# A change to a kernel

A Trainium2 kernel in raw Bass. Each change is traced through the code before it is run; then its result is given, and at the end why.

## The inputs

From the reference program:

~~~python
kernel_name = 'mk_gnn_preln_d2_gnn_r64_96c50f'
~~~

The reference program's inputs, by name, type and shape:

~~~text
x: float32 [50000, 128]
src: int32 [12500]
dst: int32 [12500]
edge_attr_128: float32 [12500, 128]
edge_weight1: float32 [12500, 1]
L0_gnn_W_in: float32 [128, 128]
L0_gnn_b_in: float32 [128]
L0_gnn_Wq: float32 [2, 128, 128]
L0_gnn_bq: float32 [2, 128]
L0_gnn_Wk: float32 [2, 128, 128]
L0_gnn_bk: float32 [2, 128]
L0_gnn_Wv: float32 [2, 128, 128]
L0_gnn_bv: float32 [2, 128]
L0_gnn_We: float32 [2, 1, 128]
L0_gnn_Wskip: float32 [2, 128, 128]
L0_gnn_bskip: float32 [2, 128]
L0_gnn_Wbeta: float32 [2, 384, 1]
L0_gnn_bn_gamma: float32 [2, 128]
L0_gnn_bn_beta: float32 [2, 128]
L1_gnn_u: float32 [64, 128]
L1_gnn_W1a: float32 [256, 256]
L1_gnn_b1a: float32 [256]
L1_gnn_W1b: float32 [256, 128]
L1_gnn_b1b: float32 [128]
L1_gnn_W2a: float32 [384, 256]
L1_gnn_b2a: float32 [256]
L1_gnn_W2b: float32 [256, 128]
L1_gnn_b2b: float32 [128]
~~~

## The kernel

This version passes the check below. Parts that the changes do not touch are left out, as marked.

~~~python
from collections import namedtuple
from contextlib import ExitStack, contextmanager
import concourse.bass as bass
from concourse import mybir
ALU = mybir.AluOpType
ACT = mybir.ActivationFunctionType
F32 = mybir.dt.float32
I32 = mybir.dt.int32
NODES, EDGES, D, HEADS, LAYERS = 50000, 12500, 128, 4, 2
HD = D // HEADS
TILE, TILES = 125, 4
CH = TILE * TILES
NCHUNK, ECHUNK = NODES // CH, EDGES // CH
# ... lines 14 to 21 left out
def made(k):
    return k + AHEAD + 1
def pipeline(eng, n, unroll, stages, peel=0):
    head = max(lag for lag, _ in stages) + peel
    turns = (n - head) // unroll
    def peeled(t):
        for lag, stage in stages:
            if 0 <= t - lag < n:
                stage(t - lag, (t - lag) % unroll, (t - lag) // unroll)
    for t in range(head):
        peeled(t)
    with eng.Fori(0, turns) as i:
        for s in range(unroll):
            for lag, stage in stages:
                d = head + s - lag
                stage(unroll * i + d, d % unroll, i + d // unroll)
    for t in range(head + unroll * turns, n + head - peel):
        peeled(t)
@contextmanager
def phase(nc, name, also=()):
# ... lines 42 to 50 left out
    with ExitStack() as ctx:
        yield Group(
            sb=lambda n, s, d=F32: ctx.enter_context(nc.sbuf_tensor(f"{name}_{n}", s, d)),
            ps=lambda n, s=(128, 512): ctx.enter_context(nc.psum_tensor(f"{name}_{n}", list(s), F32)),
            stage=lambda n: sem(n, AHEAD),
            count=lambda n: sem(n),
            loaded=lambda n, u: [sem(f"{n}{s}") for s in range(u)],
            stored=lambda n, u: [sem(f"{n}{s}", 16) for s in range(u)],
# ... lines 59 to 62 left out
def hold(sp, seen, sem, value):
    sp.wait_ge(sem, value)
    sp.sem_inc(seen, 1)
def rows_of(table, row0):
    return table[bass.ds(row0, CH), :].rearrange("(p j) f -> p (j f)", j=TILES)
def cols_of(table, col0, n=CH):
    return table[:, bass.ds(col0, n)]
# ... lines 70 to 78 left out
def flat(buf, q):
    return buf[:, q].rearrange("p j f -> p (j f)")
def tile_cols(t, j, ordered):
    return t[:, j:CH:TILES] if ordered else t[:, j * TILE:(j + 1) * TILE]
def by_tile(ps):
    return ps[:, 0:CH].rearrange("f (j p) -> f j p", j=TILES)
def in_order(t, ordered):
    return t.rearrange("f (p j) -> f j p", j=TILES) if ordered else t.rearrange("f (j p) -> f j p", j=TILES)
def prepare(nc, a, w, scratch, early):
    with phase(nc, "prep") as ph, nc.Block() as block:
        loaded, ones_made, pool_made = ph.count("loaded"), ph.count("ones_made"), ph.count("pool_made")
# ... lines 90 to 106 left out
        def _(sp):
            def load(dst, src):
# ... lines 109 to 130 left out
        def _(act):
            def load(dst, src):
# ... lines 133 to 202 left out
        def _(pe):
            pe.wait_ge(loaded, all_loaded)
            pe.wait_ge(ones_made, 8)
            for l in range(LAYERS):
                last = pe.transpose(ps[:, l * D:(l + 1) * D], w.Wskip[:, l], w.ident[:])
# ... lines 208 to 212 left out
            for h in range(2):
                last = pe.matmul(psg[:, 300 + h:301 + h], w2u[:, h * 128:(h + 1) * 128], ucol[:], start=True, stop=True)
            last.then_inc(pe_made, 1)
def norm_stats(dve, x, st, stats_made):
    for j in range(x.shape[1]):
        last = dve.bn_stats(st[:, j], x[:, j])
    last.then_inc(stats_made, 1)
def norm_aggr(dve, st, mv, stats_seen, aggr_made):
    dve.sem_inc(stats_seen, 1)
    for j in range(st.shape[1]):
        last = dve.bn_aggr(mv[:, j], st[:, j])
# ... lines 224 to 226 left out
def norm_relu(act, xn, x, rstd, nb, sem):
    for j in range(x.shape[1]):
        last = act.activation(xn[:, j], x[:, j], ACT.Relu, bias=nb[:, j:j + 1], scale=rstd[:, j:j + 1])
    last.then_inc(sem, 1)
def to_T(pe, ps, rows, ident, sem):
    for j in range(TILES):
        last = pe.transpose(ps[:, j * TILE:(j + 1) * TILE], rows[:, j], ident[0:TILE, 0:TILE])
    last.then_inc(sem, 1)
def to_rows(pe, ps, t, ident, ordered, sem):
    for j in range(TILES):
        last = pe.transpose(ps[0:TILE, j * D:(j + 1) * D], tile_cols(t, j, ordered), ident[:])
    last.then_inc(sem, 1)
def first_layer_in(nc, a, w, scratch, early):
    U, X, DST, SRC, BY_ACT = 6, 18, 4, 5, (0, 2)
    chunks = NCHUNK + 2 * ECHUNK
    rounds = chunks // U
    with phase(nc, "first", (early.written, early.flagged)) as ph:
        index = ph.sb("index", [TILE, 2, 2, TILES], I32)
        x = ph.sb("x", [TILE, X, TILES, D])
        xn = ph.sb("xn", [TILE, 2, TILES, D])
        st = ph.sb("st", [TILE, 2, TILES, 6])
        mv = ph.sb("mv", [TILE, 2, U * TILES, 2])
        rstd, nb = (ph.sb(n, [TILE, 2, U * TILES]) for n in ("rstd", "nb"))
        ve, half_bits, guess_bits = ph.sb("ve", [TILE, U * TILES]), ph.sb("half_bits", [TILE, U * TILES], I32), ph.sb("guess_bits", [TILE, U * TILES], I32)
        root, part = ph.sb("root", [TILE, 2, U * TILES]), ph.sb("part", [TILE, 2, U * TILES])
        h0, sig = ph.sb("h0", [128, 2, CH]), ph.sb("sig", [128, 2, CH])
        h1, y = ph.sb("h1", [128, U, CH]), ph.sb("y", [128, U, CH])
        cont, ywn = ph.sb("cont", [128, 2, CH]), ph.sb("ywn", [128, CH])
        psT, psW, psX, psZ = ([ph.ps(f"{n}{s}") for s in range(2)] for n in ("psT", "psW", "psX", "psZ"))
        x_loaded = ph.loaded("x_loaded", X)
# ... lines 257 to 277 left out
        with nc.Block() as block:
            @block.sync
            def _(sp):
                ph.start(sp)
                def load(k):
# ... lines 283 to 285 left out
                def load_index(k):
# ... lines 287 to 324 left out
            def _(pool):
                def fetch(k):
# ... lines 327 to 329 left out
                    end, half = (q - 2) // 2, q % 2
# ... lines 331 to 341 left out
            def _(dve):
# ... lines 343 to 348 left out
                def stats(k):
# ... lines 350 to 352 left out
                def aggr(k):
# ... lines 354 to 363 left out
                def newton(i):
                    def step(k):
                        if k % U != U - 1:
                            return
                        s = k // U % 2
                        guess = root[:, i - 1] if i else guess_bits[:].bitcast(F32)
                        after(dve.tensor_tensor(part[:, 0], ve[:], guess, ALU.mult))
                        after(dve.scalar_tensor_tensor(out=part[:, 1], in0=part[:, 0], scalar=-0.5, in1=guess, op0=ALU.mult, op1=ALU.mult))
                        if i == 2:
                            dve.wait_ge(m.xn, made(k - 2 * U))
                        after(dve.scalar_tensor_tensor(out=rstd[:, s] if i == 2 else root[:, i], in0=part[:, 1], scalar=1.5, in1=guess,
                                                       op0=ALU.add, op1=ALU.mult))
                        if i == 2:
                            dve.scalar_tensor_tensor(out=nb[:, s], in0=mv[:, s, :, 0], scalar=-1.0, in1=rstd[:, s],
                                                     op0=ALU.mult, op1=ALU.mult).then_inc(m.nb, 1)
# ... lines 379 to 397 left out
                def ystats(k):
# ... lines 399 to 414 left out
            def _(pe):
                def turn(k):
# ... lines 417 to 433 left out
            def _(act):
                def make_xn(k):
# ... lines 436 to 498 left out
def dense_second(nc, a, w, scratch):
    U = 8
    with phase(nc, "second") as ph:
# ... lines 502 to 506 left out
        sig = ph.sb("sig", [128, 2, CH])
# ... lines 508 to 523 left out
        def edges(stage, unit=4):
            def step(k, q, r):
                if q % unit == 0:
                    stage(2 * r + q // unit, q // unit, r)
            return step
        with nc.Block() as block:
            @block.sync
            def _(sp):
                ph.start(sp)
                sp.dma_start(src[:], a["src"].rearrange("(p t) -> p t", t=NCHUNK)).then_inc(src_loaded, 16)
                def load(t, q, r):
# ... lines 535 to 606 left out
            def _(dve):
# ... lines 608 to 624 left out
                def ystats(k, q, r):
                    dve.wait_ge(m.y, made(k))
                    dve.bn_stats(w.ystats[:, bass.ds(k * 6, 6)], y[:, q]).then_inc(m.ystats, 1)
                def spread(c, s, r):
# ... lines 629 to 656 left out
            def _(pe):
                def turn(k, q, r):
# ... lines 659 to 674 left out
def dense_last(nc, a, w, scratch, out):
    U = 8
    with phase(nc, "last") as ph:
# ... lines 678 to 683 left out
        xn = ph.sb("xn", [TILE, 2, TILES, D])
# ... lines 685 to 687 left out
        rstd = ph.sb("rstd", [TILE, 4, TILES])
        nb = ph.sb("nb", [TILE, 4, TILES])
        g = ph.sb("g", [128, 2, CH])
        hid = ph.sb("hid", [128, 4, 2, CH])
        o = ph.sb("o", [TILE, U, TILES, D])
        psR = [ph.ps(f"psR{s}") for s in range(2)]
        psT, psE = ph.ps("psT"), ph.ps("psE")
        psH = [ph.ps(f"psH{h}") for h in range(2)]
        psO = [ph.ps(f"psO{s}") for s in range(2)]
        y_loaded, x_loaded = ph.loaded("y_loaded", 4), ph.loaded("x_loaded", 4)
# ... lines 698 to 706 left out
        def edges(stage, unit=4):
            def step(k, q, r):
                if q % unit == 0:
                    stage(2 * r + q // unit, q // unit, r)
            return step
        with nc.Block() as block:
            @block.sync
            def _(sp):
                ph.start(sp)
                def load(t, q, r):
                    hold(sp, ph.seen, m.bn, made(2 * t + 1 - U))
                    sp.dma_start(pair_cols(yin, q), cols_of(scratch.yT, t * 2 * CH, 2 * CH)).then_inc(y_loaded[q], 16)
# ... lines 719 to 731 left out
                def load_edges(c, s, r):
                    hold(sp, ph.seen, e.rows, made(c - 2))
                    sp.dma_start(eyn[:, s], cols_of(scratch.ydT, e_col(c))).then_inc(e_loaded[s], 16)
                    sp.dma_start(ehd[:, s], cols_of(scratch.hdT, e_col(c))).then_inc(e_loaded[s], 16)
                    sp.dma_start(flat(exd, s), rows_of(scratch.xd, e_col(c))).then_inc(e_loaded[s], 16)
# ... lines 737 to 740 left out
                for s in range(2):
                    sp.wait_ge(e_stored[s], 16 + 32 * len(range(s, ECHUNK, 2)))
# ... lines 743 to 746 left out
            def _(act):
                def bn(k, q, r):
                    act.wait_ge(y_loaded[q // 2], 16 * r + 16)
                    act.wait_ge(m.turned, made(k - 2))
                    act.activation(act1[:, q % 2], yin[:, q], ACT.Relu, bias=w.bn[:, 1:2], scale=w.bn[:, 0:1]).then_inc(m.bn, 1)
                def make_xn(k, q, r):
                    act.wait_ge(m.nb, made(k))
                    act.wait_ge(m.xT, made(k - 2))
                    norm_relu(act, xn[:, q % 2], x1[:, q], rstd[:, q % 4], nb[:, q % 4], m.xn)
                def make_g(k, q, r):
                    act.wait_ge(m.xT, made(k))
                    act.wait_ge(m.hidden, made(k - 2))
                    act.activation(g[:, q % 2], psT[:, 0:CH], ACT.Identity).then_inc(m.g, 1)
                def make_hid0(k, q, r):
                    act.wait_ge(m.hidden, made(k))
                    act.wait_ge(m.o_ps, made(k - 4))
                    act.activation(hid[:, q % 4, 0], psH[0][:, 0:CH], ACT.Relu, bias=w.b2u[:, 0:1]).then_inc(m.hid0, 1)
                def edges_bn(c, s, r):
                    act.wait_ge(e_loaded[s], 48 * r + 48)
                    act.wait_ge(e.h3, made(c - 2))
                    act.activation(eact[:, s], eyn[:, s], ACT.Relu, bias=w.bn[:, 1:2], scale=w.bn_neg[:]).then_inc(e.bn, 1)
                pipeline(act, NCHUNK, U, [(9, make_hid0), (7, make_g), (5, make_xn), (0, bn), (3, edges(edges_bn))])
            @block.gpsimd
            def _(pool):
                def add_h2(k, q, r):
                    pool.wait_ge(x_loaded[q // 2], 64 * r + 64)
                    pool.wait_ge(m.x1, made(k - 4))
                    pool.tensor_tensor(xh[:, q % 4], xin[:, q], hin[:, q], ALU.add).then_inc(m.xh, 1)
                def make_rstd(k, q, r):
                    pool.wait_ge(m.aggr, made(k))
                    pool.wait_ge(m.xn, made(k - 4))
                    pool.tensor_tensor(ve[:, q % 4], mv[:, q % 4, :, 1], w.eps[0:TILE, 0:TILES], ALU.add).then_inc(m.eps, 1)
                    pool.wait_ge(m.eps, made(k))
                    pool.tensor_tensor(rstd[:, q % 4], ve[:, q % 4], w.power[0:TILE, 0:TILES], ALU.pow).then_inc(m.rstd, 1)
                def add_bias(k, q, r):
# ... lines 782 to 786 left out
            def _(dve):
                def make_x1(k, q, r):
# ... lines 789 to 793 left out
                    dve.tensor_tensor(flat(x1, q), psR[q % 2][0:TILE], flat(xh, q % 4), ALU.add).then_inc(m.x1, 1)
                def stats(k, q, r):
                    dve.wait_ge(m.x1, made(k))
                    dve.wait_ge(m.aggr, made(k - 4))
                    norm_stats(dve, x1[:, q], st[:, q % 4], m.stats)
                def aggr(k, q, r):
                    dve.wait_ge(m.stats, made(k))
                    dve.wait_ge(m.xn, made(k - 4))
                    norm_aggr(dve, st[:, q % 4], mv[:, q % 4], m.seen, m.aggr)
                def bias(k, q, r):
                    dve.wait_ge(m.rstd, made(k))
                    dve.wait_ge(m.xn, made(k - 4))
                    norm_bias(dve, nb[:, q % 4], mv[:, q % 4], rstd[:, q % 4], m.nb)
                def make_hid1(k, q, r):
                    dve.wait_ge(m.hidden, made(k))
                    dve.wait_ge(m.o_ps, made(k - 4))
                    dve.tensor_scalar(hid[:, q % 4, 1], psH[1][:, 0:CH], w.b2u[:, 1:2], 0.0, ALU.add, ALU.max).then_inc(m.hid1, 1)
                def make_o(k, q, r):
# ... lines 812 to 815 left out
                    dve.tensor_tensor(flat(o, q), psO[q % 2][0:TILE], flat(x1b, q), ALU.add).then_inc(m.o, 1)
# ... lines 817 to 820 left out
                def edges_rows(c, s, r):
                    dve.wait_ge(e.turned, made(c))
                    dve.wait_ge(e_stored[s], 32 * r + 16)
                    dve.tensor_tensor(flat(erows, s), psE[0:TILE], flat(exd, s), ALU.add).then_inc(e.rows, 1)
                pipeline(dve, NCHUNK, U, [(4, edges(edges_h3)), (6, edges(edges_rows)), (9, make_hid1), (4, bias), (2, make_x1), (11, make_o), (2, stats), (2, aggr)])
            @block.tensor
            def _(pe):
                def turn(k, q, r):
                    pe.wait_ge(m.bn, made(k))
                    pe.wait_ge(m.x1, made(k - 2))
                    to_rows(pe, psR[q % 2], act1[:, q % 2], w.ident, False, m.turned)
                def turn_back(k, q, r):
                    pe.wait_ge(m.xn, made(k))
                    pe.wait_ge(m.g, made(k - 1))
                    to_T(pe, psT, xn[:, q % 2], w.ident, m.xT)
                def hidden(k, q, r):
                    pe.wait_ge(m.g, made(k))
                    pe.wait_ge(m.hid0, made(k - 1))
                    pe.wait_ge(m.hid1, made(k - 1))
                    for h in range(2):
                        last = pe.matmul(psH[h][:, 0:CH], w.W2a[:, 0, h * 128:(h + 1) * 128], g[:, q % 2], start=True, stop=True)
                    last.then_inc(m.hidden, 1)
                def output(k, q, r):
                    pe.wait_ge(m.hid0, made(k))
                    pe.wait_ge(m.hid1, made(k))
                    pe.wait_ge(m.o, made(k - 2))
                    for j in range(TILES):
                        for h in range(2):
                            last = pe.matmul(psO[q % 2][0:TILE, j * D:(j + 1) * D], tile_cols(hid[:, q % 4, h], j, False), w.W2b[:, h],
                                             start=(h == 0), stop=(h == 1))
                    last.then_inc(m.o_ps, 1)
                def turn_edges(c, s, r):
                    pe.wait_ge(e.h3, made(c))
                    pe.wait_ge(e.rows, made(c - 1))
                    to_rows(pe, psE, eh3[:, s], w.ident, True, e.turned)
                pipeline(pe, NCHUNK, U, [(5, edges(turn_edges)), (1, turn), (8, hidden), (6, turn_back), (10, output)])
def by_edge(t):
    return t.rearrange("f (p j) -> f j p", j=TILES)
# ... lines 859 to 870 left out
def steps(n, stages):
    for t in range(min(0, min(lag for lag, _ in stages)), n + max(lag for lag, _ in stages)):
        for lag, stage in stages:
            if 0 <= t - lag < n:
                stage(t - lag)
def weight_row(a, k):
    return a["edge_weight1"][k * CH:(k + 1) * CH, :].rearrange("e o -> o e")
def compact_flags(scratch):
    t = scratch.ct[0:1, 0:CH + 1]
    return bass.AP(t.tensor, t.offset, [[CH, ECHUNK], [1, CH + 1]])
# ... lines 881 to 884 left out
def attention(nc, a, w, scratch, l):
    U, C = 4, ECHUNK
    with phase(nc, f"att{l}") as ph:
        hd, hs = ph.sb("hd", [128, C, CH]), ph.sb("hs", [128, C, CH])
        ew = ph.sb("ew", [1, U, CH])
        qs, prod = ph.sb("qs", [128, 2, CH]), ph.sb("prod", [128, 2, CH])
        sel = ph.sb("sel", [128, C, 128])
# ... lines 892 to 895 left out
        fwd, bwd, run, ex, wt = (ph.sb(n, [128, CH]) for n in ("fwd", "bwd", "run", "ex", "wt"))
# ... lines 897 to 899 left out
        vs, pv = qs, prod
        ewb = run_cont[:, :, 0:CH]
        o, sig, dx = (ph.sb(n, [128, 2, CH]) for n in ("o", "sig", "dx"))
        yn = ph.sb("yn", [128, U, CH])
        kj = dx
        bank = [ph.ps(f"bank{i}") for i in range(8)]
        psQ, psK, psS, psT = bank[0:2], bank[2:4], bank[4], bank[5]
        psV, psB = bank[0:2], bank[2:4]
        psX, psZ = [bank[4], bank[6]], [bank[5], bank[7]]
        in_loaded, ew_loaded, ewb_loaded, cont_loaded = (ph.loaded(n, U) for n in ("in_loaded", "ew_loaded", "ewb_loaded", "cont_loaded"))
        win_loaded, made_first = ph.count("win_loaded"), ph.count("made_first")
        idx = ph.sb("idx", [TILE, C, TILES], I32)
        idx_loaded, moved = ph.loaded("idx_loaded", U), ph.loaded("moved", U)
        if l == 0:
# ... lines 914 to 921 stand in the diff
        loads = 32 if l == 0 else 16
        LAST = C - 1
        with nc.Block() as block:
            @block.sync
            def _(sp):
                ph.start(sp)
                sp.wait_ge(made_first, 1)
                for h in range(HEADS):
                    sp.dma_start(cont[32 * h:32 * h + C], compact_flags(scratch)).then_inc(win_loaded, 16)
                def load_index(k):
                    q = k % U
                    if k >= U:
                        hold(sp, ph.seen, idx_loaded[q], 16 * (k // U))
                    sp.dma_start(idx[:, k], index_slot(scratch.src_row if l else scratch.end_index, k * CH)).then_inc(idx_loaded[q], 16)
                def load(k):
                    q = k % U
                    if k >= U:
                        hold(sp, ph.seen, in_loaded[q], loads * (k // U))
# ... lines 940 to 945 stand in the diff
                    sp.dma_start(ewb[:, q], weight_row(a, k).to_broadcast([128, CH])).then_inc(ewb_loaded[q], 16)
                def load_weight(k):
                    q = k % U
                    hold(sp, ph.seen, m.v, made(k - U))
                    sp.dma_start(ew[:, q], weight_row(a, k)).then_inc(ew_loaded[q], 16)
                def load_cont(k):
                    q = k % U
                    hold(sp, ph.seen, m.yn, made(k - U))
                    if k < U:
                        hold(sp, ph.seen, m.kj, made(LAST))
                    sp.dma_start(run_cont[:, q], cont_window(scratch, k * CH)).then_inc(cont_loaded[q], 16)
                def store(k):
# ... lines 958 to 964 stand in the diff
                steps(C, [(0, load_weight), (0, load_cont), (4, store)])
# ... lines 966 to 971 stand in the diff
                    pe.wait_ge(moved[k % U], 16 * TILES * (k // U + 1))
                    pe.wait_ge(m.hs, made(k - 1))
                    to_T(pe, psT, rows[:, k % U], w.ident, m.xT)
                def query_key(k):
                    s = k % 2
                    pe.wait_ge(in_loaded[k % U], loads * (k // U + 1))
                    if l == 1:
                        pe.wait_ge(m.hs, made(k))
                    pe.wait_ge(m.qs, made(k - 2))
# ... lines 981 to 986 stand in the diff
                def value(k):
                    if k < 2:
                        pe.wait_ge(m.kj, made(LAST))
                        pe.wait_ge(m.qs, made(LAST))
                    pe.wait_ge(ew_loaded[k % U], 16 * (k // U + 1))
                    pe.wait_ge(m.vs, made(k - 2))
                    pe.matmul(psV[k % 2][:, 0:CH], w.Wv[:, l], hs[:, k], start=True, stop=False)
                    pe.matmul(psV[k % 2][:, 0:CH], w.We[:, l], ew[:, k % U], start=False, stop=True).then_inc(m.v, 1)
                def spread(k):
                    pe.wait_ge(m.weight, made(0))
                    pe.wait_ge(m.pv, made(k - 2))
                    pe.matmul(psB[k % 2][:, 0:CH], sel[:, k], wt[:], start=True, stop=True).then_inc(m.spread, 1)
                def skip(k):
                    pe.wait_ge(m.dx, made(k - 2))
                    pe.wait_ge(m.sig, made(k - 2))
                    pe.matmul(psX[k % 2][:, 0:CH], w.Wskip[:, l], hd[:, k], start=True, stop=True)
                    pe.matmul(psZ[k % 2][:, 0:CH], w.gate_h[:, l], hd[:, k], start=True, stop=False).then_inc(m.xz, 1)
# ... lines 1004 to 1010 stand in the diff
                pool.memset(cont[:], 0.0).then_inc(made_first, 1)
                if l == 0:
                    pool.iota(er[:], [[CH, C], [1, TILES], [0, MAPW]], base=NODES, channel_multiplier=TILES).then_inc(made_first, 1)
                    pool.wait_ge(made_first, 2)
                def fetch(k):
                    q = k % U
                    pool.wait_ge(idx_loaded[q], 16 * (k // U) + 16)
                    pool.wait_ge(m.xT, made(k - U))
                    gather(pool, ph.seen, rows[:, q], scratch.h2, idx[:, k], moved[q])
                def scatter(k):
                    q = k % U
                    pool.wait_ge(idx_loaded[q], 16 * (k // U) + 16)
                    scatter_ends(pool, ph.seen, scratch.node_map, er[:, k], idx[:, k], moved[q])
                steps(C, [(0, fetch if l else scatter)])
            @block.scalar
            def _(act):
                def source(k):
                    act.wait_ge(m.xT, made(k))
                    act.activation(by_edge(hs[:, k]), by_tile(psT), ACT.Identity).then_inc(m.hs, 1)
                def query(k):
# ... lines 1031 to 1036 stand in the diff
                    act.activation(vs[:, k % 2], psV[k % 2][:, 0:CH], ACT.Identity, bias=w.bv[:, l:l + 1]).then_inc(m.vs, 1)
                def gate(k):
# ... lines 1039 to 1045 stand in the diff
            @block.vector
            def _(dve):
                n = 0
                def after(ins):
                    nonlocal n
                    n += 1
                    ins.then_inc(compact, 1)
                    dve.wait_ge(compact, n)
                def product(k):
                    s = k % 2
                    dve.wait_ge(ewb_loaded[k % U], 16 * (k // U + 1))
                    dve.wait_ge(m.qk, made(k))
                    dve.scalar_tensor_tensor(out=kj[:, s], in0=ewb[:, k % U], scalar=w.We_col[:, l:l + 1], in1=psK[s][:, 0:CH],
                                             op0=ALU.mult, op1=ALU.add).then_inc(m.kj, 1)
                    dve.wait_ge(m.kj, made(k))
                    dve.wait_ge(m.qs, made(k))
                    dve.wait_ge(m.score, made(k - 2))
                    dve.scalar_tensor_tensor(out=prod[:, s], in0=kj[:, s], scalar=w.bk[:, l:l + 1], in1=qs[:, s],
                                             op0=ALU.add, op1=ALU.mult).then_inc(m.prod, 1)
# ... lines 1065 to 1089 left out
                for z, none in ((zmax, -BIG), (zsum, 0.0)):
                    dve.memset(z[:, 0, 31:32], none)
                    last = dve.memset(z[:, 1, 0:1], none)
                after(last)
                after(dve.tensor_tensor(ind[:], w.ident[:, 0:32], w.ident[:, 32:64], ALU.add))
                after(dve.tensor_tensor(ind[:], ind[:], w.ident[:, 64:96], ALU.add))
                after(dve.tensor_tensor(ind[:], ind[:], w.ident[:, 96:128], ALU.add))
                after(dve.tensor_tensor(sel[:], w.blocks[:].rearrange("p (o m) -> p o m", o=1).to_broadcast([128, C, 128]),
                                        ind[:, 0:C].rearrange("p (c o) -> p c o", o=1).to_broadcast([128, C, 128]), ALU.mult))
# ... lines 1099 to 1104 left out
                steps(C, [(0, product)])
                score = psS[:, 0:CH]
                dve.wait_ge(m.score, made(LAST))
                if l == 1:
                    dve.wait_ge(rcnt_stored, 16)
                after(dve.tensor_tensor_scan(fwd[:], apart[:, 0:CH], score, -BIG, ALU.add, ALU.max))
# ... lines 1111 to 1115 left out
                dve.tensor_tensor(run[:], score, run[:], ALU.subtract).then_inc(shifted, 1)
# ... lines 1117 to 1125 left out
                dve.tensor_tensor(wt[:], ex[:], bwd[:], ALU.mult).then_inc(m.weight, 1)
                def weigh(k):
                    s = k % 2
                    dve.wait_ge(m.spread, made(k))
                    dve.wait_ge(m.vs, made(k))
                    dve.tensor_tensor(pv[:, s], psB[s][:, 0:CH], vs[:, s], ALU.mult).then_inc(m.pv, 1)
                def total(k):
                    s, q = k % 2, k % U
                    dve.wait_ge(cont_loaded[q], 16 * (k // U + 1))
                    dve.wait_ge(m.gated, made(k - 2))
                    dve.wait_ge(m.pv, made(k))
                    dve.wait_ge(m.o, made(k - 1))
                    dve.tensor_tensor_scan(o[:, s], run_cont[:, q, 0:CH], pv[:, s], o[:, 1 - s, CH - 1:CH] if k else 0.0,
                                           ALU.mult, ALU.add).then_inc(m.o, 1)
                def combine(k):
                    s, q = k % 2, k % U
                    dve.wait_ge(m.xz, made(k))
                    dve.wait_ge(m.o, made(k))
                    dve.scalar_tensor_tensor(out=dx[:, s], in0=psX[s][:, 0:CH], scalar=w.bskip[:, l:l + 1], in1=o[:, s],
                                             op0=ALU.add, op1=ALU.subtract).then_inc(m.dx, 1)
                    dve.wait_ge(m.sig, made(k))
                    dve.wait_ge(m.dx, made(k))
                    dve.tensor_tensor(dx[:, s], sig[:, s], dx[:, s], ALU.mult).then_inc(m.gx, 1)
                    dve.wait_ge(m.gx, made(k))
                    dve.tensor_tensor(dx[:, s], dx[:, s], o[:, s], ALU.add).then_inc(m.y, 1)
                    dve.wait_ge(m.y, made(k))
                    dve.wait_ge(yn_stored[q], 16 * (k // U) + 16)
                    dve.wait_ge(m.ystats, made(k - U))
                    dve.scalar_tensor_tensor(out=yn[:, q], in0=run_cont[:, q, 1:CH + 1], scalar=-1.0, in1=dx[:, s], op0=ALU.add, op1=ALU.mult).then_inc(m.yn, 1)
                    dve.wait_ge(m.yn, made(k))
                    dve.bn_stats(w.ends[:, k * 6:k * 6 + 6], yn[:, q]).then_inc(m.ystats, 1)
                steps(C, [(0, weigh), (0, total), (1, combine)])
def edge_last(nc, a, w, scratch, out):
    U = 4
    N2 = 2 * TILES
    with phase(nc, "elast") as ph:
# ... lines 1162 to 1177 stand in the diff
        psT = [ph.ps(f"psT{s}") for s in range(2)]
# ... lines 1179 to 1188 stand in the diff
        with nc.Block() as block:
            @block.sync
            def _(sp):
                ph.start(sp)
                def load(k, q, r):
                    hold(sp, ph.seen, m.stats, made(k - U))
                    sp.dma_start(si[:, q], index_slot(scratch.src_row, k * CH)).then_inc(idx_loaded[q], 16)
                    hold(sp, ph.seen, m.xb, made(k - U))
# ... lines 1197 to 1204 stand in the diff
                    sp.dma_start(rcnt[:, q], run_row(scratch.rcnt, k * CH)).then_inc(run_loaded[q], 16)
                def load_ends(k, q, r):
                    if not (isinstance(r, int) and r == 0):
                        hold(sp, ph.seen, placed[q], per * r)
                    sp.dma_start(ends[:, q], index_slot(scratch.end_index, k * CH)).then_inc(ends_loaded[q], 16)
                pipeline(sp, ECHUNK, U, [(0, load), (1, load_attr), (2, load_run), (5, load_ends)], peel=U)
            @block.gpsimd
            def _(pool):
                def fetch(k, q, r):
                    pool.wait_ge(idx_loaded[q], 16 * r + 16)
                    pool.wait_ge(m.xn, made(k - U))
                    gather(pool, ph.seen, x[:, q, TILES:N2], scratch.x1, si[:, q], moved[q])
                def place(k, q, r):
                    pool.wait_ge(ends_loaded[q], 16 * r + 16)
                    pool.wait_ge(m.o, made(k))
                    scatter_ends(pool, ph.seen, out, o[:, q], ends[:, q], placed[q])
                pipeline(pool, ECHUNK, U, [(0, fetch), (7, place)], peel=U)
                for q in range(U):
                    pool.wait_ge(placed[q], per * len(range(q, ECHUNK, U)))
            @block.vector
            def _(dve):
                dve.memset(tot[:, 1, CH - 1:CH], 0.0).then_inc(m.init, 1)
                dve.wait_ge(m.init, made(0))
                def stats(k, q, r):
                    dve.wait_ge(moved[q], per * r + per)
                    dve.wait_ge(x_loaded[q], 16 * r + 16)
                    dve.wait_ge(m.aggr, made(k - U))
                    norm_stats(dve, x[:, q], st[:, q], m.stats)
                def aggr(k, q, r):
                    dve.wait_ge(m.stats, made(k))
                    dve.wait_ge(m.xn, made(k - U))
                    norm_aggr(dve, st[:, q], mv[:, q], m.aggr_seen, m.aggr)
                def bias(k, q, r):
                    dve.wait_ge(m.sd, made(k))
                    dve.wait_ge(m.xn, made(k - U))
# ... lines 1240 to 1249 stand in the diff
                    dve.tensor_tensor(xb[:, q], x[:, q, 0:TILES], w.b2b[:].rearrange("p (o f) -> p o f", o=1).to_broadcast([TILE, TILES, D]), ALU.add).then_inc(m.xb, 1)
                def total(k, q, r):
                    s = q % 2
                    dve.wait_ge(m.msg, made(k))
                    dve.wait_ge(m.tot, made(k - 1))
                    dve.wait_ge(run_loaded[q], 32 * r + 32)
                    dve.tensor_tensor_scan(tot[:, s], cont[:, q], msg[:, s], tot[:, 1 - s, CH - 1:CH], ALU.mult, ALU.add).then_inc(m.tot, 1)
                    dve.wait_ge(m.tot, made(k))
                    dve.wait_ge(m.hidden2, made(k - 2))
                    dve.tensor_tensor(mean[:, s], tot[:, s], rcnt[:, q], ALU.mult).then_inc(m.mean, 1)
                def half2(k, q, r):
                    dve.wait_ge(m.hidden2, made(k))
                    dve.wait_ge(m.o_ps, made(k - 2))
                    dve.tensor_scalar(hid2[:, q % 2, 1], psG[1][:, 0:CH], w.b2u[:, 1:2], 0.0, ALU.add, ALU.max).then_inc(m.hid21, 1)
                def output(k, q, r):
                    dve.wait_ge(m.o_ps, made(k))
                    dve.wait_ge(m.xb, made(k))
# ... lines 1267 to 1278 stand in the diff
                    last.then_inc(m.xT, 1)
                def message(k, q, r):
                    pe.wait_ge(m.hid0, made(k))
                    pe.wait_ge(m.hid1, made(k))
                    pe.wait_ge(m.msg, made(k - 1))
                    pe.matmul(psM[:, 0:CH], w.W1b[:, 0], hid[:, q % 2, 0], start=True, stop=False)
                    pe.matmul(psM[:, 0:CH], w.W1b[:, 1], hid[:, q % 2, 1], start=False, stop=True).then_inc(m.psm, 1)
                def output(k, q, r):
                    pe.wait_ge(m.hid20, made(k))
                    pe.wait_ge(m.hid21, made(k))
                    pe.wait_ge(m.o, made(k - 1))
                    for j in range(TILES):
                        for h in range(2):
# ... lines 1292 to 1310 stand in the diff
                    pe.wait_ge(m.hid20, made(k - 1))
                    pe.wait_ge(m.hid21, made(k - 1))
                    for h in range(2):
# ... lines 1314 to 1320 stand in the diff
                    act.wait_ge(m.aggr, made(k))
                    act.wait_ge(m.xn, made(k - U))
                    act.activation(sd[:, q], mv[:, q, :, 1], ACT.Sqrt, bias=w.eps[0:TILE, 0:1]).then_inc(m.sd, 1)
                def make_xn(k, q, r):
                    act.wait_ge(m.nb, made(k))
                    act.wait_ge(m.xT, made(k - 2))
                    norm_relu(act, xn[:, q % 2], x[:, q], rstd[:, q], nb[:, q], m.xn)
                def make_g(k, q, r):
                    act.wait_ge(m.xT, made(k))
                    act.wait_ge(m.hidden2, made(k - U))
                    act.activation(by_edge(g[:, q, 0]), by_tile(psT[0]), ACT.Identity)
                    act.activation(by_edge(g[:, q, 1]), by_tile(psT[1]), ACT.Identity).then_inc(m.g, 1)
                def make_msg(k, q, r):
# ... lines 1334 to 1352 stand in the diff
        ct=dram("ct", (1, EDGES + 1)), rcnt=dram("rcnt", (1, EDGES)), end_index=dram("end_index", (EDGES,), I32),
        node_map=dram("node_map", (NODES, MAPW), I32),
        src_row=dram("src_row", (EDGES,), I32),
        hT=dram("hT", (128, NODES)), yT=dram("yT", (128, NODES)),
# ... lines 1357 to 1363 stand in the diff
        w = Group(
            W_in=sb("W_in", [128, D]), Wq=sb("Wq", [128, L, D]), Wk=sb("Wk", [128, L, D]), Wv=sb("Wv", [128, L, D]),
            Wskip=sb("Wskip", [128, L, D]), We=sb("We", [1, L, D]), We_col=sb("We_col", [128, L]), gate_h=sb("gate_h", [128, L, D]),
            gate_out=sb("gate_out", [128, L, D]), heads=sb("heads", [128, D + 32]), blocks=sb("blocks", [128, D]), ident=sb("ident", [128, 128]),
            W1a=sb("W1a", [128, 2, 256]), W1b=sb("W1b", [128, 2, D]), W2a=sb("W2a", [128, 2, 256]),
            W2b=sb("W2b", [128, 2, D]), b_in=sb("b_in", [128, 1]), bq=sb("bq", [128, L]), bk=sb("bk", [128, L]),
            bv=sb("bv", [128, L]), bskip=sb("bskip", [128, L]), gamma=sb("gamma", [128, L]), beta=sb("beta", [128, L]),
            gate_b=sb("gate_b", [128, L]), gate_bh=sb("gate_bh", [128, L]), b1a=sb("b1a", [128, 2]),
            b1b=sb("b1b", [128, 1]), b2u=sb("b2u", [128, 2]), b2b=sb("b2b", [TILE, D]),
            power=sb("power", [128, 2 * TILES]), eps=sb("eps", [128, 2 * TILES]), two=sb("two", [128, 1]),
            ystats=sb("ystats", [128, 6 * NCHUNK]), ends=sb("ends", [128, 6 * ECHUNK]), wends=sb("wends", [128, 6 * ECHUNK]),
            bn=sb("bn", [128, 2]), bn_neg=sb("bn_neg", [128, 1]))
        with ExitStack() as opening:
            kept = lambda n, s, d=I32: opening.enter_context(nc.sbuf_tensor(n, s, d))
            early = Group(cont=kept("flags", [ECHUNK, CH + 1], F32), endi=kept("endi", [ECHUNK, CH]),
# ... lines 1379 to 1389 left out
_INS = ['x', 'src', 'dst', 'edge_attr_128', 'edge_weight1', 'L0_gnn_W_in', 'L0_gnn_b_in', 'L0_gnn_Wq', 'L0_gnn_bq',
# ... lines 1391 to 1407 left out
~~~

## The check

Each version is built for the chip and then run in the instruction-level simulator with its race detector on. The run must end, and the outputs must be finite and agree with the reference within bounds. A version can fail by a data race, a semaphore race, a deadlock, NaN or inf, wrong values, a read of memory that it has not written, or a refusal by the build. The simulator fills memory that was never written with NaN and refuses most reads of bytes that still belong to an earlier tile. The race detector takes semaphore waits and drains, with what follows from them, as order. Queue order serves between TensorE's matmuls and transposes, except in the row-tile case below; on another engine it does not order a compute instruction's write after an earlier compute instruction's read, whatever the distance. It also counts as data races, when nothing orders them, two engines on one PSUM bank and 32-partition quadrant, reads included; two matmuls from different row tiles of one tiling mode into one bank and quadrant; and two Pool instructions in which different Q7 cores both read or both write the same 16 partitions, the cores being counted from each operand's start partition. A wait on an engine's compute instruction covers its earlier compute instructions. Most reads of SBUF or PSUM bytes last written under another tensor's name are refused, padding included.

## Change 1, to the kernel above

~~~diff
--- before.py
+++ after.py
@@ -914,8 +914,12 @@
             er = ph.sb("er", [TILE, C, TILES, MAPW], I32)
         else:
             rows = ph.sb("rows", [TILE, U, TILES, D])
+            eT, eh = wt, (o, sig)
+            ea = yn[0:TILE].rearrange("p u e -> p (u e)")[:, 0:2 * TILES * D].rearrange("p (s j f) -> p s j f", s=2, j=TILES)
+            ea_loaded, eh_stored = ph.loaded("ea_loaded", 2), ph.stored("eh_stored", 2)
+            psA, psP = bank[6], bank[7]
         yn_stored = ph.stored("yn_stored", U)
-        names = "xT hs qk qs kj prod score weight spread v vs pv o xz gated sig dx gx y yn ystats"
+        names = "eaT eT eh0 eh1 attr0 attr1 xT hs qk qs kj prod score weight spread v vs pv o xz gated sig dx gx y yn ystats"
         m = Group(**{n: ph.stage(n + "_made") for n in names.split()})
         compact, shifted, exps_made = (ph.count(n) for n in ("compact_step", "shifted", "exps_made"))
         counted, rcnt_stored = ph.count("counted"), ph.count("rcnt_stored")
@@ -940,6 +944,13 @@
                     sp.dma_start(hd[:, k], cols_of(scratch.hdT, k * CH)).then_inc(in_loaded[q], 16)
                     if l == 0:
                         sp.dma_start(hs[:, k], cols_of(scratch.hsT, k * CH)).then_inc(in_loaded[q], 16)
+                def load_attr(k):
+                    hold(sp, ph.seen, m.eaT, made(k - 2))
+                    sp.dma_start(flat(ea, k % 2), rows_of(a["edge_attr_128"], k * CH)).then_inc(ea_loaded[k % 2], 16)
+                def store_attr(k):
+                    hold(sp, ph.seen, m.eh1, made(k))
+                    for h in range(2):
+                        sp.dma_start(cols_of(scratch.ehT[h], k * CH), eh[h][:, k % 2]).then_inc(eh_stored[k % 2], 16)
                 def load_weights_wide(k):
                     q = k % U
                     hold(sp, ph.seen, m.kj, made(k - U))
@@ -958,7 +969,7 @@
                     q = k % U
                     hold(sp, ph.seen, m.yn, made(k))
                     sp.dma_start(cols_of(scratch.ydT, k * CH), yn[:, q]).then_inc(yn_stored[q], 16)
-                steps(C, [(0, load_index), (0, load), (0, load_weights_wide)])
+                steps(C, [(0, load_index), (0, load), (0, load_weights_wide)] + [(0, load_attr), (5, store_attr)] * l)
                 if l == 1:
                     sp.wait_ge(counted, 1)
                     sp.dma_start(scratch.rcnt.rearrange("o (c e) -> (o c) e", e=CH), bwd[0:C]).then_inc(rcnt_stored, 16)
@@ -966,6 +977,9 @@
                 for q in range(U):
                     sp.wait_ge(yn_stored[q], 16 + 16 * len(range(q, C, U)))
                     sp.wait_ge(moved[q], 16 * TILES * len(range(q, C, U)))
+                if l == 1:
+                    for s in range(2):
+                        sp.wait_ge(eh_stored[s], 16 + 32 * len(range(s, C, 2)))
             @block.tensor
             def _(pe):
                 def turn(k):
@@ -981,6 +995,16 @@
                     pe.wait_ge(m.kj, made(k - 2))
                     pe.matmul(psQ[s][:, 0:CH], w.Wq[:, l], hd[:, k], start=True, stop=True)
                     pe.matmul(psK[s][:, 0:CH], w.Wk[:, l], hs[:, k], start=True, stop=True).then_inc(m.qk, 1)
+                def turn_attr(k):
+                    pe.wait_ge(ea_loaded[k % 2], 16 * (k // 2 + 1))
+                    pe.wait_ge(m.eT, made(k - 1))
+                    to_T(pe, psA, ea[:, k % 2], w.ident, m.eaT)
+                def attr_part(h):
+                    def step(k):
+                        pe.wait_ge(m.eT, made(k))
+                        pe.wait_ge(m.eh1 if h == 0 else m.eh0, made(k - 1 + h))
+                        pe.matmul(psP[:, 0:CH], w.W1a[:, 1, h * 128:(h + 1) * 128], eT[:], start=True, stop=True).then_inc(m.attr1 if h else m.attr0, 1)
+                    return step
                 def score(k):
                     pe.wait_ge(m.prod, made(k))
                     pe.matmul(psS[:, 0:CH], w.heads[:, 31 - k:159 - k], prod[:, k % 2], start=(k == 0), stop=(k == LAST)).then_inc(m.score, 1)
@@ -1004,7 +1028,10 @@
                 def gate(k):
                     pe.wait_ge(m.o, made(k))
                     pe.matmul(psZ[k % 2][:, 0:CH], w.gate_out[:, l], o[:, k % 2], start=False, stop=True).then_inc(m.gated, 1)
-                steps(C, [(0, turn)] * l + [(l, query_key), (l + 1, score)])
+                if l == 1:
+                    steps(C, [(0, turn), (0, turn_attr), (1, attr_part(0)), (1, query_key), (1, attr_part(1)), (2, score)])
+                else:
+                    steps(C, [(0, query_key), (1, score)])
                 steps(C, [(0, value), (0, spread), (1, skip), (1, gate)])
             @block.gpsimd
             def _(pool):
@@ -1031,6 +1058,16 @@
                     act.wait_ge(m.qk, made(k))
                     act.wait_ge(m.prod, made(k - 2))
                     act.activation(qs[:, k % 2], psQ[k % 2][:, 0:CH], ACT.Identity, bias=w.bq[:, l:l + 1]).then_inc(m.qs, 1)
+                def attr_T(k):
+                    act.wait_ge(m.eaT, made(k))
+                    act.wait_ge(m.attr1, made(k - 1))
+                    act.activation(by_edge(eT[:]), by_tile(psA), ACT.Identity).then_inc(m.eT, 1)
+                def attr_out(h):
+                    def step(k):
+                        act.wait_ge(m.attr1 if h else m.attr0, made(k))
+                        act.wait_ge(eh_stored[k % 2], 32 * (k // 2) + 16)
+                        act.activation(eh[h][:, k % 2], psP[:, 0:CH], ACT.Identity, bias=w.b1a[:, h:h + 1]).then_inc(m.eh1 if h else m.eh0, 1)
+                    return step
                 def value(k):
                     act.wait_ge(m.v, made(k))
                     act.wait_ge(m.pv, made(k - 2))
@@ -1039,7 +1076,10 @@
                     act.wait_ge(m.gated, made(k))
                     act.wait_ge(m.gx, made(k - 2))
                     act.activation(sig[:, k % 2], psZ[k % 2][:, 0:CH], ACT.Sigmoid, bias=w.gate_b[:, l:l + 1]).then_inc(m.sig, 1)
-                steps(C, [(0, source)] * l + [(l, query)])
+                if l == 1:
+                    steps(C, [(0, source), (1, attr_out(0)), (1, query), (1, attr_out(1)), (0, attr_T)])
+                else:
+                    steps(C, [(0, query)])
                 act.wait_ge(shifted, 1)
                 act.activation(ex[:], run[:], ACT.Exp).then_inc(exps_made, 1)
                 steps(C, [(0, value), (1, gate)])
@@ -1162,16 +1202,15 @@
         si, ends = (ph.sb(n, [TILE, U, TILES], I32) for n in ("si", "ends"))
         x = ph.sb("x", [TILE, U, N2, D])
         xb = ph.sb("xb", [TILE, U, TILES, D])
-        ea = ph.sb("ea", [TILE, U, TILES, D])
+        eh = ph.sb("eh", [128, U, 2, CH])
         xn = ph.sb("xn", [TILE, 2, N2, D])
         st = ph.sb("st", [TILE, U, N2, 6])
         mv = ph.sb("mv", [TILE, U, N2, 2])
         sd = ph.sb("sd", [TILE, U, N2])
         rstd, nb = ph.sb("rstd", [TILE, U, N2]), ph.sb("nb", [TILE, U, N2])
         g = ph.sb("g", [128, U, 2, CH])
-        eT = ph.sb("eT", [128, 2, CH])
         cont, rcnt = ph.sb("cont", [128, U, CH]), ph.sb("rcnt", [128, U, CH])
-        hid, hid2 = ph.sb("hid", [128, 2, 2, CH]), ph.sb("hid2", [128, 2, 2, CH])
+        pre, hid, hid2 = ph.sb("pre", [128, 2, 2, CH]), ph.sb("hid", [128, 2, 2, CH]), ph.sb("hid2", [128, 2, 2, CH])
         msg, tot = (ph.sb(n, [128, 2, CH]) for n in ("msg", "tot"))
         mean = ph.sb("mean", [128, 2, CH])
         o = ph.sb("o", [TILE, U, TILES, D])
@@ -1179,10 +1218,10 @@
         psH = [ph.ps(f"psH{s}") for s in range(2)]
         psG = [ph.ps(f"psG{s}") for s in range(2)]
         psM, psO = ph.ps("psM"), ph.ps("psO")
-        idx_loaded, ends_loaded, x_loaded, ea_loaded, run_loaded = (
-            ph.loaded(n, U) for n in ("idx_loaded", "ends_loaded", "x_loaded", "ea_loaded", "run_loaded"))
+        idx_loaded, ends_loaded, x_loaded, eh_loaded, run_loaded = (
+            ph.loaded(n, U) for n in ("idx_loaded", "ends_loaded", "x_loaded", "eh_loaded", "run_loaded"))
         moved, placed = ph.loaded("moved", U), ph.loaded("placed", U)
-        names = ("xb stats aggr_seen aggr sd rstd nb xn xT g eaT eT hid0 hid1 hidden psm msg tot mean "
+        names = ("xb stats aggr_seen aggr sd rstd nb xn xT g pre0 pre1 hid0 hid1 hidden psm msg tot mean "
                  "hidden2 hid20 hid21 o_ps o init")
         m = Group(**{n: ph.stage(n + "_made") for n in names.split()})
         per = 16 * TILES
@@ -1197,8 +1236,9 @@
                     hold(sp, ph.seen, m.xn, made(k - U))
                     sp.dma_start(x[:, q, 0:TILES].rearrange("p j f -> p (j f)"), rows_of(scratch.x1, NODES + k * CH)).then_inc(x_loaded[q], 16)
                 def load_attr(k, q, r):
-                    hold(sp, ph.seen, m.eaT, made(k - U))
-                    sp.dma_start(flat(ea, q), rows_of(a["edge_attr_128"], k * CH)).then_inc(ea_loaded[q], 16)
+                    hold(sp, ph.seen, m.pre1, made(k - U))
+                    for h in range(2):
+                        sp.dma_start(eh[:, q, h], cols_of(scratch.ehT[h], k * CH)).then_inc(eh_loaded[q], 16)
                 def load_run(k, q, r):
                     hold(sp, ph.seen, m.mean, made(k - U))
                     sp.dma_start(cont[:, q], run_row(scratch.ct, k * CH)).then_inc(run_loaded[q], 16)
@@ -1240,10 +1280,13 @@
                     dve.reciprocal(rstd[:, q], sd[:, q]).then_inc(m.rstd, 1)
                     dve.wait_ge(m.rstd, made(k))
                     norm_bias(dve, nb[:, q], mv[:, q], rstd[:, q], m.nb)
-                def half(k, q, r):
+                def add_attr(k, q, r):
                     dve.wait_ge(m.hidden, made(k))
-                    dve.wait_ge(m.psm, made(k - 2))
-                    dve.tensor_scalar(hid[:, q % 2, 1], psH[1][:, 0:CH], w.b1a[:, 1:2], 0.0, ALU.add, ALU.max).then_inc(m.hid1, 1)
+                    dve.wait_ge(eh_loaded[q], 32 * r + 32)
+                    dve.wait_ge(m.hid0, made(k - 2))
+                    dve.tensor_tensor(pre[:, q % 2, 0], psH[0][:, 0:CH], eh[:, q, 0], ALU.add).then_inc(m.pre0, 1)
+                    dve.wait_ge(m.hid1, made(k - 2))
+                    dve.tensor_tensor(pre[:, q % 2, 1], psH[1][:, 0:CH], eh[:, q, 1], ALU.add).then_inc(m.pre1, 1)
                 def add_bias(k, q, r):
                     dve.wait_ge(x_loaded[q], 16 * r + 16)
                     dve.wait_ge(m.o, made(k - U))
@@ -1267,12 +1310,12 @@
                     if not (isinstance(r, int) and r == 0):
                         dve.wait_ge(placed[q], per * r)
                     dve.tensor_tensor(flat(o, q), psO[0:TILE], flat(xb, q), ALU.add).then_inc(m.o, 1)
-                pipeline(dve, ECHUNK, U, [(2, bias), (0, stats), (0, aggr), (6, output), (3, add_bias), (4, total), (5, half2), (3, half)], peel=U)
+                pipeline(dve, ECHUNK, U, [(2, bias), (0, stats), (0, aggr), (6, output), (3, add_bias), (4, total), (5, half2), (3, add_attr)], peel=U)
             @block.tensor
             def _(pe):
                 def turn(k, q, r):
                     pe.wait_ge(m.xn, made(k))
-                    pe.wait_ge(m.eT, made(k - 1))
+                    pe.wait_ge(m.g, made(k - 1))
                     for j in range(TILES):
                         for s in range(2):
                             last = pe.transpose(psT[s][:, j * TILE:(j + 1) * TILE], xn[:, q % 2, s * TILES + j], w.ident[0:TILE, 0:TILE])
@@ -1292,19 +1335,12 @@
                             last = pe.matmul(psO[0:TILE, j * D:(j + 1) * D], tile_cols(hid2[:, q % 2, h], j, True), w.W2b[:, h],
                                              start=(h == 0), stop=(h == 1))
                     last.then_inc(m.o_ps, 1)
-                def turn_attr(k, q, r):
-                    pe.wait_ge(ea_loaded[q], 16 * r + 16)
+                def hidden(k, q, r):
                     pe.wait_ge(m.g, made(k))
-                    for j in range(TILES):
-                        last = pe.transpose(psT[0][:, j * TILE:(j + 1) * TILE], ea[:, q, j], w.ident[0:TILE, 0:TILE])
-                    last.then_inc(m.eaT, 1)
-                def hidden(k, q, r):
-                    pe.wait_ge(m.eT, made(k))
-                    pe.wait_ge(m.hid0, made(k - 1))
-                    pe.wait_ge(m.hid1, made(k - 1))
+                    pe.wait_ge(m.pre0, made(k - 1))
+                    pe.wait_ge(m.pre1, made(k - 1))
                     for h in range(2):
-                        pe.matmul(psH[h][:, 0:CH], w.W1a[:, 0, h * 128:(h + 1) * 128], g[:, q, 1], start=True, stop=False)
-                        last = pe.matmul(psH[h][:, 0:CH], w.W1a[:, 1, h * 128:(h + 1) * 128], eT[:, q % 2], start=False, stop=True)
+                        last = pe.matmul(psH[h][:, 0:CH], w.W1a[:, 0, h * 128:(h + 1) * 128], g[:, q, 1], start=True, stop=True)
                     last.then_inc(m.hidden, 1)
                 def hidden2(k, q, r):
                     pe.wait_ge(m.mean, made(k))
@@ -1314,7 +1350,7 @@
                         pe.matmul(psG[h][:, 0:CH], w.W2a[:, 0, h * 128:(h + 1) * 128], g[:, q, 0], start=True, stop=False)
                         last = pe.matmul(psG[h][:, 0:CH], w.W2a[:, 1, h * 128:(h + 1) * 128], mean[:, q % 2], start=False, stop=True)
                     last.then_inc(m.hidden2, 1)
-                pipeline(pe, ECHUNK, U, [(3, turn), (6, output), (4, message), (3, turn_attr), (5, hidden2), (3, hidden)])
+                pipeline(pe, ECHUNK, U, [(3, turn), (6, output), (4, message), (5, hidden2), (3, hidden)])
             @block.scalar
             def _(act):
                 def deviation(k, q, r):
@@ -1334,19 +1370,17 @@
                     act.wait_ge(m.psm, made(k))
                     act.wait_ge(m.tot, made(k - 2))
                     act.activation(msg[:, q % 2], psM[:, 0:CH], ACT.Identity, bias=w.b1b[:, 0:1]).then_inc(m.msg, 1)
-                def make_eT(k, q, r):
-                    act.wait_ge(m.eaT, made(k))
-                    act.wait_ge(m.hidden, made(k - 2))
-                    act.activation(by_edge(eT[:, q % 2]), by_tile(psT[0]), ACT.Identity).then_inc(m.eT, 1)
-                def half(k, q, r):
-                    act.wait_ge(m.hidden, made(k))
+                def halves(k, q, r):
+                    act.wait_ge(m.pre0, made(k))
                     act.wait_ge(m.psm, made(k - 2))
-                    act.activation(hid[:, q % 2, 0], psH[0][:, 0:CH], ACT.Relu, bias=w.b1a[:, 0:1]).then_inc(m.hid0, 1)
+                    act.activation(hid[:, q % 2, 0], pre[:, q % 2, 0], ACT.Relu).then_inc(m.hid0, 1)
+                    act.wait_ge(m.pre1, made(k))
+                    act.activation(hid[:, q % 2, 1], pre[:, q % 2, 1], ACT.Relu).then_inc(m.hid1, 1)
                 def half2(k, q, r):
                     act.wait_ge(m.hidden2, made(k))
                     act.wait_ge(m.o_ps, made(k - 2))
                     act.activation(hid2[:, q % 2, 0], psG[0][:, 0:CH], ACT.Relu, bias=w.b2u[:, 0:1]).then_inc(m.hid20, 1)
-                pipeline(act, ECHUNK, U, [(3, make_g), (2, make_xn), (4, make_msg), (3, make_eT), (5, half2), (3, half), (1, deviation)])
+                pipeline(act, ECHUNK, U, [(3, make_g), (2, make_xn), (4, make_msg), (5, half2), (3, halves), (1, deviation)])
 def program(nc, a, out):
     dram = lambda n, s, d=F32: nc.dram_tensor(n, s, d, kind="Internal").ap()
     scratch = Group(
@@ -1357,7 +1391,7 @@
         h2=dram("h2_rows", (NODES + EDGES, D)), x1=dram("x1_rows", (NODES + EDGES, D)),
         xd=dram("xd_rows", (EDGES, D)), x1d=dram("x1d_rows", (EDGES, D)),
         hdT=dram("hdT", (128, EDGES)), hsT=dram("hsT", (128, EDGES)), ydT=dram("ydT", (128, EDGES)),
-        ywT=dram("ywT", (128, EDGES)))
+        ywT=dram("ywT", (128, EDGES)), ehT=[dram(f"ehT{h}", (128, EDGES)) for h in range(2)])
     with ExitStack() as ctx:
         sb = lambda n, s, d=F32: ctx.enter_context(nc.sbuf_tensor(n, s, d))
         L = LAYERS
~~~

### Trace

1. Hunks in order.
 - `attention`, l=1: `eT` aliases `wt`, `eh` aliases `(o, sig)`, and `ea` aliases the first 1024 floats of `yn[0:TILE]`. `psA` is bank 6 and `psP` bank 7. New semaphores are `ea_loaded`, `eh_stored` and six stages.
 - SP: `load_attr`, `store_attr` at lag 5, and tail waits on `eh_stored`.
 - PE: `turn_attr`, `attr_part(0/1)` and a new order.
 - ACT: `attr_T`, `attr_out(0/1)` and a new order.
 - `edge_last`: `ea` and `eT` go, `eh` and `pre` arrive; DVE `add_attr` replaces `half`, ACT `halves` replaces `half` and `make_eT`. PE loses `turn_attr`, and `hidden` becomes one matmul per half.
 - `program`: DRAM `ehT[0..1]`, each (128, EDGES).

2. Shapes. `yn` holds 4*500 = 2000 floats per partition, and 2*4*128 = 1024 fit. The view starts at partition 0 with 125 rows. `to_T` transposes [125,128] into 128 partitions by 125 columns of bank 6, four times, giving 500 columns. `attr_part` writes 500 fp32 columns, inside 2 KiB. The aliases are views that keep the tensor names of `wt`, `o`, `sig` and `yn`, so every read of `ea`, `eT` and `eh` follows a write under the same name. These are legal.

3. Could the new l=1 loop deadlock? PE at turn t runs turn(t), turn_attr(t), part0(t-1), query_key(t-1), part1(t-1), score(t-2). ACT runs source(t), out0(t-1), query(t-1), out1(t-1), attr_T(t).
 - t=0: turn_attr(0) needs `ea_loaded[0]` at 16 and `eT` made(-1). ACT attr_T(0) follows.
 - t=1: turn_attr(1) needs eT(0), which exists. part0(0) needs eT(0) and eh1(-1). out0(0) follows, part1(0) needs eh0(0), out1(0) follows, then attr_T(1) needs attr1(0).
 - Store feedback, k=10: out0(10) needs `eh_stored[0]` at 32*5+16 = 176, so store 8 must finish. SP issues store 8 at t=13, after load_weights_wide(13), which holds kj(9), and load_attr(13), which holds eaT(11). eaT(11) is PE turn 11, ahead of part0(10), and it needs eT(10) from ACT turn 10, ahead of out0(10). kj(9) needs qk(9), from PE turn 10. No cycle appears.
 - Last: store 22 is issued at t=27 with no loads in front of it, so out0(24), waiting for 400, is released.

4. Do the single buffers hold inside the loop? `psP`: part1(k) waits for eh0(k), and part0(k) for eh1(k-1). `eT`: attr_T(k) waits for attr1(k-1). `psA`: turn_attr(k) waits for eT(k-1). `ea` slot: load_attr(k) holds eaT(k-2). `eh` slot: out0(k) and out1(k) wait for 32*(k//2)+16, all stores through k-2. Each reuse is guarded.

5. After the loop, who next writes the borrowed memory?
 - `wt`: DVE writes it after m.score(LAST). score(24) is at PE turn 26 and part1(24) at turn 25, so the wait covers the reads. Whether left-out DVE lines touch `wt` earlier cannot be seen.
 - `yn`: combine(0) follows xz(0) on PE, which is after turn_attr(24).
 - Banks 6 and 7: skip(1) comes after spread(0), which waits for m.weight. `ex` is made by ACT's Exp, issued after out1(24), and `wt` is computed from `ex`. The wait on `exps_made` is in left-out DVE lines. With it, the bank-7 read is covered.

6. `o` and `sig` have another reader: the store DMA. store_attr(24) reads `o[:, 0]` and `sig[:, 0]`; store_attr(23) reads slot 1. Which waits observe their completion? `eh_stored[0]` starts at 16 and reaches 16+32*13 = 432 after store 24; `eh_stored[1]` reaches 400 after store 23. ACT's largest waits are 400 on slot 0 (k=24, covering stores through 22) and 32*11+16 = 368 on slot 1 (k=23, covering through 21). The waits for 432 and 400 stand only in SP's tail, after all of the second `steps`.

7. The next writers are DVE `total(0)`, `tensor_tensor_scan(o[:, s], ...)`, and ACT gate(0), `act.activation(sig[:, k % 2], ...)`. total(0) waits for cont_loaded[0] at 16, gated(-2), pv(0) and o(-1). gate(0) waits for gated(0) and gx(-2). None names `eh_stored`. The semaphore is new, so an unchanged left-out line cannot wait on it.

8. Does another edge carry store 24's completion? SP issues store 24 at t=29, waits for `counted`, stores `rcnt`, then issues load_weight(0) and load_cont(0). Their holds are m.v(-4), m.yn(-4) and m.kj(LAST), which say nothing of the stores. DVE waits for `rcnt_stored` and `cont_loaded`, later DMAs of the same issuing engine. The Trainium skill's DMA page says completion is not FIFO per issuing engine and names the completion semaphore as the order an author has. It does grant that a later descriptor on one ring implies earlier reads finished. That is a descriptor-level property, whereas the check counts semaphore waits and drains and what follows from them. The write of `o[:, 0]` after the DMA's read is therefore unordered, as are `o[:, 1]` against store 23 and both `sig` slots.

9. `edge_last`. DVE add_attr(k) waits for hidden(k), eh_loaded[q] at 32r+32 (two DMAs of 16), and hid0/hid1(k-2) before overwriting `pre`. PE hidden(k) waits for pre0 and pre1(k-1) before overwriting `psH`. ACT halves waits for psm(k-2). `psT`: turn(k) waits for g(k-1), and both ACT reads precede that increment. load_attr holds pre1(k-4). Each `tensor_tensor` takes only one PSUM input, which the PSUM page of the Trainium skill allows.

10. Order in `edge_last`. bias(t-2) on DVE needs sd(t-2), from ACT turn t-1, behind halves(t-4), which needs pre(t-4) from DVE turn t-1. message(t-4) needs hid1(t-4) from ACT turn t-1. No cycle. Values: eh = W1a[1]^T e + b1a, then Relu(psH + eh), equal to the old expression. The tail waits in `attention` complete `ehT` before it is read here.

11. Space. `edge_last` gains 16000+8000-8192-4000 = 11808 bytes per partition. Its buffers come to about 127 KB beside about 20 KB of weights, well below 208 KiB.

12. Forecast: the build and loop progress look sound, and the arithmetic agrees. The fault met first is the unordered overwrite of `o`/`sig` in layer 1's second half against the last two attribute stores. It depends on no timing if order is taken from semaphores; the remaining doubt is whether the detector credits queue order between DMAs for reads. A data race is expected.

Verdict before the run: it fails with a data race (chance of passing: 22 in 100).

### Result

The version passed the check. It also gave the right result on a Trainium2 chip.

## Why change 1 passed

A near version deadlocked:

~~~text
DeadlockException: Deadlock detected!
simulate(): machine quiescent with 10 timeline(s) still parked — deadlock:
  Core 0: ACT waits for PE, PE waits for ACT.
  The program has branches, so an instruction said to be still to come may never run.
  Core 0: ACT is stuck at I-16659 (Activation, kernel.py:1064): att1_attr1_made (Sem142) is 20 and must be >= 21. PE I-15326 (Matmult, kernel.py:1006) would add 1, but PE is stuck at it; 24 more instructions would add to it.
[cut]
~~~

From that version to this one:

~~~diff
--- before.py
+++ after.py
@@ -1078,5 +1078,5 @@
                     act.activation(sig[:, k % 2], psZ[k % 2][:, 0:CH], ACT.Sigmoid, bias=w.gate_b[:, l:l + 1]).then_inc(m.sig, 1)
                 if l == 1:
-                    steps(C, [(0, source), (0, attr_T), (1, attr_out(0)), (1, query), (1, attr_out(1))])
+                    steps(C, [(0, source), (1, attr_out(0)), (1, query), (1, attr_out(1)), (0, attr_T)])
                 else:
                     steps(C, [(0, query)])
~~~

The easiest place to break is layer 1's crossed PE/ACT order around single-buffered `eT` and `psP`.

`attr_T(1)` waits for `attr1(0)`. PE's `attr_part(1)` for item 0 waits for `eh0(0)`, which ACT's `attr_out(0)` makes. So in ACT's turn 1 the call of `attr_out(0)` for item 0 must come before `attr_T(1)`; `attr_out(1)` for item 0 need not, since PE's `attr_part(1)` for item 0 does not wait for it. The line that keeps this is `steps(C, [(0, source), (1, attr_out(0)), (1, query), (1, attr_out(1)), (0, attr_T)])`.

The near version put `attr_T` second. Its message shows ACT needing `att1_attr1_made` at 21 while it is 20, with PE stuck at the Matmult that would add 1. That matches `made(0)` with AHEAD = 20, which the numbers imply, and 24 further items of 25. PE's own wait is not printed; by the code it is for `eh0(0)`.

The borrowed `o` and `sig` are likely covered through SP's queue. `total(0)` waits for `cont_loaded[0]`, raised by a DMA that SP issues after store 24. The DMA page says that when a later descriptor of one queue on one engine completes, earlier ones have finished reading. `gate(0)` inherits this through `gated(0)` and `o(0)`. No message confirms that the detector credits it.

The trace in hindsight. Step 8 went wrong. It found the edge, `dve.wait_ge(cont_loaded[q], 16 * (k // U + 1))` on a load issued after the last `store_attr`, and cited the page's guarantee about earlier reads. It then dropped this as "a descriptor-level property", assuming without support that the checker gives it no weight.

The hazard is only a write after a DMA's read, exactly what that sentence covers. The "not FIFO" sentence in the same step concerns full completion, which a later read of `ehT` would need; the tail waits for 432 and 400 on `eh_stored` supply that. Printed code showed the issue order: all of `store_attr`, then `load_cont(0)`, then `total(0)` and `gate(0)`.

Step 7's fact that no writer names `eh_stored` is true but does not prove a race, and step 12 called it independent of timing. Step 3 traced the real deadlock risk correctly, ending turn 1 with `attr_T(1)`. The counts in steps 6 and 11 recount correctly.

To carry over. When SBUF borrowed as a store's source is rewritten, check whether the writer waits on a later DMA of the same queue and engines: by the DMA page that covers the earlier read. When work is interleaved over single buffers, walk both engines' turn 1 in listed order.
